# A change to a kernel

A Trainium2 kernel in raw Bass. Each change is traced through the code before it is run; then its result is given, and at the end why.

## The inputs

From the reference program:

~~~python
kernel_name = 'mk_macaron_d1_jaxref_r4_b155b3'
~~~

The reference program's inputs, by name, type and shape:

~~~text
L0_attn_x: float32 [4, 2048, 256]
L0_attn_Wq: float32 [256, 256]
L0_attn_Wk: float32 [256, 256]
L0_attn_Wv: float32 [256, 256]
L0_attn_Wr: float32 [256, 64]
L0_attn_Wo: float32 [256, 256]
L0_ffn_gate_w: float32 [8, 256]
L0_ffn_w1: float32 [8, 256, 256]
L0_ffn_w2: float32 [8, 256, 256]
~~~

## The kernel

This version passes the check below. Parts that the changes do not touch are left out, as marked.

~~~python
import concourse.bass as bass
from concourse import mybir
from contextlib import ExitStack
import numpy as np
F32 = mybir.dt.float32
BF16 = mybir.dt.bfloat16
I32 = mybir.dt.int32
ALU = mybir.AluOpType
ACT = mybir.ActivationFunctionType
AX = mybir.AxisListType
P = 128
D = 256
# ... lines 13 to 69 left out
        before = sb("before", [P, P], BF16)
# ... lines 71 to 587 left out
                    pe.wait_ge(gathered[q], (e // 2 + 1) * 16 * J)
                    for s in range(2):
                        free(1 + s)
                        for t in range(J // 2):
                            for k in range(DK):
                                last = pe.transpose(ring[1 + s][:, k, t * P:(t + 1) * P],
                                                    rows[q][:, s * (J // 2) + t, k * P:(k + 1) * P], ident[:, :])
                        last.then_inc(turned_ps, 1)
                    pe.wait_ge(idx_hi_ready, min(e + 2, NE))
                    for s in range(2):
                        pe.wait_ge(turned, e * 3 + 2 + s)
                        for f in range(FK):
                            n = 2 * s + f
                            if e >= 1 or n >= 2:
                                pe.wait_ge(h_ready, e * 4 + n - 1)
                            for k in range(DK):
                                last = pe.matmul(bank[n % 2][:, :], w1T[q][:, k, f * P:(f + 1) * P],
                                                 xeT[:, k, s * 512:(s + 1) * 512], start=(k == 0), stop=(k == DK - 1))
                            last.then_inc(h_ps, 1)
                    for j in range(J):
                        pe.wait_ge(h_ready, e * 4 + (2 if j < J // 2 else 4))
                        if e >= 1 or j >= 2:
                            pe.wait_ge(y_ready, e * J + j - 1)
                        for f in range(FK):
                            last = pe.matmul(bank[2 + j % 2][:, 0:D], hT[:, f, j * P:(j + 1) * P],
                                             w2T[q][:, f, :], start=(f == 0), stop=(f == FK - 1))
                        last.then_inc(y_ps, 1)
                for q in range(2):
                    slots(q)
                for e in range(NE):
                    expert(e)
                    if e + 2 < NE:
                        slots(e + 2)
def build_attention(nc, x, Wq, Wk, Wv, Wr, Wo, q_parts, k_parts, B):
    N = x.shape[0]
    S = N // B
    TB = S // P
    T = N // P
    H, K = 16, Wr.shape[1] // 16
    HD = D // H
    NF = HD // 2
    HK = H * K
    VW = HD + 1
    EPS = 1e-8
    HALF_SCALE = HD ** -0.25
    LIMIT = 40.0
    MAX_POS = 2048 - 1
    ROPE_BASE = 10000.0
    PARTS = 3
    KQ = 6 * HD
    KS = KQ + 2
    Q_ROWS = [(0, 3, 0), (3, 2, 0), (5, 1, 0)]
    K_ROWS = [(0, 3, 0), (3, 2, 1), (5, 1, 2)]
    CH = 4
    HALF = P // 2
    NC = TB // CH
    HEADS = B * H
    G = 2
    GP = G * P
    PB = TB // G
# ... lines 648 to 654 stand in the diff
    NH = G * H
    NEG = -1e30
    ROUND = 1.5 * 2.0 ** 23
    PI = float(np.pi)
    TWO_PI_HI = 6.28125
    TWO_PI_LO = 2.0 * PI - TWO_PI_HI
    freq = [float(f) for f in np.float32(1.0) / np.float32(ROPE_BASE) ** (np.arange(0, HD, 2, dtype=np.float32) / HD)]
    NR = sum(1 for f in freq if f * MAX_POS > 3.0)
    assert (TB, H, K, NC, HEADS, NF, NR) == (16, 16, 4, 4, T, 8, 6) and PHASES[-1][-1] == NC - 1
    visits = [(b * H + h, phase) for b in range(B) for phase in PHASES for h in range(H)]
    V = len(visits)
    units, first_unit, end_of, pieces = [], [], {}, []
    for v, (i, phase) in enumerate(visits):
        first_unit.append(len(units))
        for c in phase:
            units += [(v, c, 2 * p, 0) for p in range(2 * c)] + [(v, c, CH * c, 0), (v, c, CH * c + 2, 2)]
            end_of[len(units) - 1] = len(end_of)
        tiles = [CH * c + t for c in phase for t in range(CH)]
        pieces.append([(t, a, min(1024, (t + 1) * P - a)) for t in tiles for a in range(0, (t + 1) * P, 1024)])
    U = len(units)
    first_unit.append(U)
    block_of = [sum(1 for e in end_of if e < u) for u in (range(U))]
    piece_base = [sum(len(p) for p in pieces[:v]) for v in range(V + 1)]
    def pairs_for(v):
        i, phase = visits[v]
        return i // H * PB + (phase[-1] + 1) * CH // G
    def tiles_of(v):
        phase = visits[v][1]
        return phase[0] * CH, CH * len(phase)
    def blocks_until(pair):
        b, c = pair // PB, pair % PB * G // CH
        return 1 + max(block_of[u] for u in end_of if visits[units[u][0]][0] // H == b and units[u][1] == c)
    def place(u, n):
        v, c, j, t0 = units[u]
        if j < CH * c:
            return 0, n * 512
        return (n, n * 512) if t0 == 0 else (2 + n, n * 256)
    def width(u):
        t, at = place(u, 1)
        return at + (CH - t) * P
    NP = max(len(p) for p in pieces)
    NT = max(tiles_of(v)[1] for v in range(V))
    turns, at = [], 0
    while at < U:
        m = len(turns)
        turns.append((at, SHORT if m < N_SHORT else LONG))
        at += turns[-1][1]
    posts, free = {}, 0
    for post in range(TAIL):
        done = max(u for u in end_of if block_of[u] < blocks_until(post))
        m = max(free, min(n for n, (start, size) in enumerate(turns) if start > done))
        posts[m], free = post, m + 1
    assert len(posts) == TAIL and max(posts) < len(turns)
    def new_of(m):
        return LEAD + m if LEAD + m < TP else None
    def fin_of(m):
        return LEAD + m - 1 if LEAD + m - 1 < TP else None
    with ExitStack() as ctx:
        def sb(n, shape, dt=F32):
            return ctx.enter_context(nc.sbuf_tensor(f"at_{n}", shape, dt))
# ... lines 715 to 723 left out
        before = sb("before", [P, P])
# ... lines 725 to 775 left out
        BURST = 26
# ... lines 777 to 815 left out
        def schedule(lead, first_visit, unit, last_projections):
# ... lines 817 to 819 left out
            for m, (start, size) in enumerate(turns):
                for at in range(min(size, U - start)):
                    unit(start + at, at, size == SHORT, new_of(m), fin_of(m), posts.get(m))
# ... lines 823 to 827 left out
                held["flag"] = eng.value_load(bounded[0:1, pairs - 1:pairs], min_val=0, max_val=1)
            return held["flag"]
        with nc.Block() as block:
            @block.sync
            def _(sp):
                sp.sem_inc(s["shift_loaded"], 32)
                for w, to in ((Wq, w_in[:, :, 0:D]), (Wk, w_in[:, :, D:2 * D]), (Wv, w_all[:, :, 2 * D:3 * D]),
                              (Wr, w_all[:, :, 3 * D:]), (Wo, wo[:, :, :])):
                    sp.dma_start(to, w.rearrange("(k p) n -> p k n", p=P)).then_inc(s["w_loaded"], 16)
                sp.dma_start(xin[:, :, :], x_v[0]).then_inc(s["x_loaded"], 16)
                held = {}
                def load_head(v):
                    q, (i, phase) = v % 2, visits[v]
                    if v >= 2:
                        sp.wait_ge(s["av_done"], first_unit[v - 1] + PRIME_E)
                    sp.wait_ge(s["part_stored"], pairs_for(v) * 64)
                    q0, k1 = phase[0] * 512, (phase[-1] + 1) * 512
                    for (dst, src, rows) in ((qT, q_parts, Q_ROWS), (kT, k_parts, K_ROWS)):
                        for at, n, first in rows:
                            if src is q_parts:
                                part, s0 = src[i, :, first:first + n, q0:k1].rearrange("d a s -> a d s"), q0
                            else:
                                part, s0 = src[i, :, first, 0:k1].unsqueeze(0).to_broadcast([n, HD, k1]), 0
                            sp.dma_start(dst[q][at * HD:(at + n) * HD, s0:k1], part).then_inc(qk_loaded[q], 16)
                def load_shift(v):
                    q = v % 2
                    t0, n = tiles_of(v)
                    with sp.If(scores_bounded(sp, v, held) < 1):
                        sp.wait_ge(s["shift_ready"], v + 1)
                        for r in range(2):
                            sp.dma_start(qT[q][KQ + r:KQ + r + 1, t0 * P:(t0 + n) * P], shift[0:n, r, :]).then_inc(s["shift_loaded"], 16)
                    with sp.Else():
                        sp.sem_inc(s["shift_loaded"], 32)
                def load_x(new):
                    if new is not None and new + 1 < TP:
                        sp.wait_ge(s["xn_ready"], new + 1)
                        sp.dma_start(xin[:, :, :], x_v[new + 1]).then_inc(s["x_loaded"], 16)
                def store_parts(fin):
                    if fin is not None:
                        sp.wait_ge(s["lo_ready"], fin + 1)
                        at = (fin % PB) * GP
                        for n, dst in enumerate((q_pair, k_pair)):
                            for e in range(2):
                                sp.dma_start(dst[fin // PB, :, e, :, at:at + GP], parts[:, 2 * e + n, :, :]).then_inc(s["part_stored"], 16)
                def lead(new, fin):
                    load_x(new)
                    store_parts(fin)
                def first_visit():
                    load_head(0)
                    load_shift(0)
                    load_head(1)
                def unit(u, at, short, new, fin, post):
                    if u + 2 in first_unit and u + 2 < U:
                        load_shift(first_unit.index(u + 2))
                    if u - 1 in first_unit:
                        v = first_unit.index(u - 1) + 1
                        if 1 < v < V:
                            load_head(v)
                    if at == 0:
# ... lines 887 to 893 stand in the diff
                def load_residual(post, q):
                    if post > TAIL:
                        sp.wait_ge(s["post_summed"], post - 1)
                    elif post > 0:
                        sp.wait_ge(s["post_summed"], post)
                    sp.dma_start(xres[q], x_v[post]).then_inc(res_loaded[q], 16)
                def store_output(post, q):
                    sp.wait_ge(s["post_summed"], post + 1)
                    sp.dma_start(x_v[post], yout[q]).then_inc(out_stored[q], 16)
                def last_projections():
                    for q in range(2):
                        load_residual(TAIL + q, q)
                    for post in range(TAIL, TP):
                        store_output(post, post % 2)
                        if post + 2 < TP:
                            load_residual(post + 2, post % 2)
                schedule(lead, first_visit, unit, last_projections)
                for q in range(2):
                    sp.wait_ge(out_stored[q], (TAIL if q == 0 else 0) * 16 + (TP - TAIL) // 2 * 16)
            @block.gpsimd
            def _(pool):
                ch = Chain(pool, s["pool_step"])
                identity(pool, ch, ident[:, :])
                ch(pool.tensor_copy(ident_b[:, :], ident[:, :]))
                ch(pool.tensor_scalar(minus_b[:, :], ident[:, :], -1.0, None, ALU.mult))
                ch(pool.memset(before[:, :], 1.0))
                ch(pool.affine_select(out=before[:, :], in_=before[:, :], compare_op=ALU.is_gt, fill=0.0,
                                      base=0, pattern=[[1, P]], channel_multiplier=-1))
                for m, a in ((late_kq, 1), (late_qk, -1)):
                    ch(pool.memset(m[:, :], 0.0))
                    ch(pool.affine_select(out=m[:, :], in_=m[:, :], compare_op=ALU.is_ge, fill=NEG,
                                          base=0, pattern=[[a, P]], channel_multiplier=-a))
                ch(pool.memset(ones[:, :], 1.0))
                for f in range(NF):
                    ch(pool.memset(freq_t[:, f, :], freq[f]))
                    ch(pool.memset(cos1[:, f, :], float(np.cos(freq[f]) - 1.0)))
                    ch(pool.memset(sin1[:, f, :], float(np.sin(freq[f]))))
                ch(pool.memset(half_pi[:, :], PI / 2))
                for q in range(2):
                    ch(pool.memset(qT[q][KQ:KS, :], 0.0))
                    ch(pool.memset(kT[q][KQ:KS, :], 1.0))
                pool.memset(eps_t[:, :], EPS).then_inc(s["consts_ready"], 1)
                def weigh_values(v):
                    q, i, pairs = v % 2, visits[v][0], pairs_for(v)
                    n = sum(tiles_of(v))
                    if v >= 2:
                        pool.wait_ge(s["av_done"], first_unit[v - 1] + PRIME_E)
                    pool.wait_ge(s["p_ready"], pairs)
                    pool.wait_ge(s["vr_copied"], pairs * 2)
                    vv, pp = values_of(i)[:, 0:n, :], of_head(prob[:, :, :], i)[:, 0:n, :]
                    pool.tensor_tensor(val[q][:, 0:n, :, HD], pp, eps_t[:, :].unsqueeze(2).to_broadcast([P, n, K]),
                                       ALU.add).then_inc(s["val_ready"], 1)
                    pool.wait_ge(s["val_ready"], v * 2 + 1)
                    pool.tensor_tensor(val[q][:, 0:n, :, 0:HD], vv.unsqueeze(2).to_broadcast([P, n, K, HD]),
                                       val[q][:, 0:n, :, HD].unsqueeze(3).to_broadcast([P, n, K, HD]),
                                       ALU.mult).then_inc(s["val_ready"], 1)
                def add_up(t):
                    pool.wait_ge(s["pos_ps"], t + 1)
                    if t > 0:
                        pool.wait_ge(s["acc_ready"], t)
                    pp = of_pair(prob[:, :, :], t)
                    if t % PB == 0:
                        pool.tensor_tensor(acc[:, :], pp[:, 0, :], pp[:, 1, :], ALU.add).then_inc(s["acc_ready"], 1)
                        return
                    ch(pool.tensor_tensor(acc[:, :], acc[:, :], pp[:, 0, :], ALU.add))
                    pool.tensor_tensor(acc[:, :], acc[:, :], pp[:, 1, :], ALU.add).then_inc(s["acc_ready"], 1)
                def first_visit():
                    weigh_values(0)
                    weigh_values(1)
                def unit(u, at, short, new, fin, post):
                    if u - 2 in first_unit:
# ... lines 965 to 971 stand in the diff
            def _(act):
                act.wait_ge(s["w_loaded"], 16 * 5)
                act.wait_ge(s["consts_ready"], 1)
                act.sem_inc(s["exp_ready"], PRIME_S)
                for k in range(DK):
                    for n in range(2):
                        last = act.activation(
                            w_all[:, k, 0:2 * D].rearrange("p (e n h f) -> p n e h f", e=2, n=2, f=NF)[:, n],
                            w_in[:, k, n * D:(n + 1) * D].rearrange("p (h e f) -> p e h f", e=2, f=NF), ACT.Copy, scale=HALF_SCALE)
                last.then_inc(s["w_scaled"], 1)
                act.preload_act_table_set("natural_log_exp_and_others")
                def rsqrt(t):
                    act.wait_ge(s["var_ready"], t + 1)
                    act.activation(logv[:, :], var[:, :], ACT.Ln).then_inc(s["act_step"], 1)
                    act.wait_ge(s["act_step"], t + 1)
                    act.activation(rs0[:, :], logv[:, :], ACT.Exp, scale=-0.5).then_inc(s["rs_ready"], 1)
                def weights(u):
                    w = width(u)
                    act.wait_ge(s["s_ps"], u + 1)
                    act.wait_ge(s["av_done"], u + 1)
                    act.activation(ew[u % NE_BUF][:, 0:w], ring[u % 2][:, 0:w], ACT.Exp).then_inc(s["exp_ready"], 1)
                rsqrt(0)
                def steps(new, fin, post=None):
                    def copy_turned():
                        if new is not None:
                            act.wait_ge(s["xnT_ps"], new + 1)
                            act.activation(turned[0][:, :, :], bank(0).rearrange("p (n c) -> p n c", c=P),
                                           ACT.Copy).then_inc(s["turned_ready"], 1)
                    def copy_v_logits():
                        if new is not None:
                            act.wait_ge(s["vr_ps"], new + 1)
                            if new > 0:
                                act.wait_ge(s["p_ready"], new)
                            sv = side[:, :].rearrange("p (g c) -> p g c", g=G)
                            act.activation(logit[:, :].rearrange("p (g c) -> p g c", g=G), sv[:, :, D:D + HK],
                                           ACT.Copy).then_inc(s["vr_copied"], 1)
                            act.activation(values_of_pair(new), sv[:, :, 0:D], ACT.Copy).then_inc(s["vr_copied"], 1)
                    def copy_outputs():
                        if post is not None:
                            act.wait_ge(s["oT_ps"], post + 1)
                            act.activation(turned[1][:, :, :], bank(1).rearrange("p (n c) -> p n c", c=P),
                                           ACT.Copy).then_inc(s["oT_copied"], 1)
                    def softmax_exp():
                        if new is not None:
                            act.wait_ge(s["lg_shifted"], new + 1)
                            act.activation(lexp[:, :], logit[:, :], ACT.Exp).then_inc(s["p_exped"], 1)
                    def high_part():
                        if fin is not None:
                            act.wait_ge(s["qkT_ps"], fin + 1)
                            act.wait_ge(s["part_stored"], fin * 64)
                            act.activation(parts[:, :, 0, :], side[:, :].rearrange("p (n c) -> p n c", c=GP),
                                           ACT.Copy).then_inc(s["hi_ready"], 1)
                    def middle_part():
                        if fin is not None:
                            act.wait_ge(s["hi_off"], fin + 1)
                            act.activation(parts[:, :, 1, :], side[:, :].rearrange("p (n c) -> p n c", c=GP),
                                           ACT.Copy).then_inc(s["mid_ready"], 1)
                    def low_part():
                        if fin is not None:
                            act.wait_ge(s["mid_off"], fin + 1)
                            act.activation(parts[:, :, 2, :], side[:, :].rearrange("p (n c) -> p n c", c=GP),
                                           ACT.Copy).then_inc(s["lo_ready"], 1)
                    def square():
                        if fin is not None:
                            act.wait_ge(s["roped"], fin + 1)
                            act.activation(squares, qkr, ACT.Square).then_inc(s["squared"], 1)
                    def trig():
                        if new is not None:
                            act.wait_ge(s["angle_ready"], new + 1)
                            act.activation(cs[:, 1, :], angle[:, :], ACT.Sin)
                            act.activation(cs[:, 0, :], angle_abs, ACT.Sin, bias=half_pi[:, 0:1], scale=-1.0).then_inc(s["trig_ready"], 1)
                            act.preload_act_table_set("natural_log_exp_and_others")
                    def copy_qk():
                        if new is not None:
                            act.wait_ge(s["qk_ps"], new + 1)
                            if new > 1:
                                act.wait_ge(s["roped"], new - 1)
                            act.activation(qk[new % 2][:, :, :], side[:, :].rearrange("p (g c) -> p g c", g=G), ACT.Copy).then_inc(s["qk_copied"], 1)
                    def next_rsqrt():
                        if new is not None and new + 1 < TP:
                            rsqrt(new + 1)
                    return (copy_turned, copy_v_logits, copy_outputs, softmax_exp, square, high_part, middle_part, low_part, trig,
                            copy_qk, next_rsqrt)
                def lead(new, fin):
                    (copy_turned, copy_v_logits, copy_outputs, softmax_exp, square, high_part, middle_part, low_part, trig,
                     copy_qk, next_rsqrt) = steps(new, fin)
# ... lines 1058 to 1064 stand in the diff
                    if at in where:
                        steps(new, fin, post)[where.index(at)]()
                    weights(u)
                def last_projections():
                    for post in range(TAIL, TP):
                        q = post % 2
                        act.wait_ge(s["oT_ps"], post + 1)
                        act.activation(turned[q][:, :, :], bank(q).rearrange("p (n c) -> p n c", c=P),
                                       ACT.Copy).then_inc(s["oT_copied"], 1)
                schedule(lead, lambda: None, unit, last_projections)
            @block.vector
            def _(dve):
                ch = Chain(dve, s["dve_step"])
                held = {}
                dve.sem_inc(s["u_taken"], PRIME_U)
                dve.sem_inc(s["max_taken"], PRIME_M)
                dve.wait_ge(s["consts_ready"], 1)
                ch(dve.memset(sq_max[:, :], 0.0))
                def statistics(t):
                    dve.wait_ge(s["x_loaded"], t * 16 + 16)
                    for g in range(G):
                        ch.add(dve.bn_stats(stats[:, g, :], xin[:, g, :]))
                    ch.wait()
                    for g in range(G):
                        ch.add(dve.bn_aggr(mv[:, g, :], stats[:, g, :]))
                    ch.wait()
                    dve.tensor_scalar(var[:, :], mv[:, :, 1], LN_EPS, None, ALU.add).then_inc(s["var_ready"], 1)
                def normalise(t):
                    dve.wait_ge(s["rs_ready"], t + 1)
                    dve.wait_ge(s["var_ready"], t + 1)
                    ch(dve.tensor_tensor(rs1[:, :], rs0[:, :], rs0[:, :], ALU.mult))
                    ch(dve.tensor_tensor(rs1[:, :], rs1[:, :], var[:, :], ALU.mult))
                    ch(dve.tensor_scalar(rs1[:, :], rs1[:, :], -0.5, 1.5, ALU.mult, ALU.add))
                    ch(dve.tensor_tensor(rs1[:, :], rs1[:, :], rs0[:, :], ALU.mult))
                    if t > 0:
                        dve.wait_ge(s["xnT_ps"], t)
                    for g in range(G):
                        last = dve.tensor_scalar(xn[:, g, :], xin[:, g, :], mv[:, g, 0:1], rs1[:, g:g + 1], ALU.subtract, ALU.mult)
                    last.then_inc(s["xn_ready"], 1)
                def shift_logits(t):
                    dve.wait_ge(s["vr_copied"], t * 2 + 1)
                    lv = logit[:, :].rearrange("p (n k) -> p n k", k=K)
                    ch(dve.tensor_reduce(small[:, :], lv, AX.X, ALU.max))
                    dve.tensor_tensor(lv, lv, small[:, :].unsqueeze(2).to_broadcast([P, NH, K]), ALU.subtract).then_inc(s["lg_shifted"], 1)
                def node_softmax(t):
                    dve.wait_ge(s["p_exped"], t + 1)
                    ev = lexp[:, :].rearrange("p (n k) -> p n k", k=K)
                    ch(dve.tensor_reduce(small[:, :], ev, AX.X, ALU.add))
                    ch(dve.reciprocal(small[:, :], small[:, :]))
                    dve.tensor_tensor(of_pair(prob[:, :, :], t).rearrange("p g (h k) -> p (g h) k", k=K), ev,
                                      small[:, :].unsqueeze(2).to_broadcast([P, NH, K]), ALU.mult).then_inc(s["p_ready"], 1)
                def probabilities(t):
                    return of_pair(prob[:, :, :], t).rearrange("p g n -> p (g n)")
                def positions(t):
                    dve.wait_ge(s["pos_ps"], t + 1)
                    dve.tensor_scalar(pos[:, :], side[:, 0:NK], 0.0, float(MAX_POS), ALU.max, ALU.min).then_inc(s["pos_taken"], 1)
                    dve.wait_ge(s["pos_taken"], t + 1)
                    ch(dve.tensor_copy(pos_i[:, :], pos[:, :]))
                    ch(dve.tensor_copy(base_t[:, :], pos_i[:, :]))
                    ch(dve.tensor_tensor(over_t[:, :], base_t[:, :], pos[:, :], ALU.is_gt))
                    ch(dve.tensor_tensor(base_t[:, :], base_t[:, :], over_t[:, :], ALU.subtract))
# ... lines 1126 to 1194 left out
                    dve.wait_ge(s["av_done"], u + 1 + PRIME_E)
                    pp = of_head(prob[:, :, :], i)[:, c * CH:(c + 1) * CH, :]
                    dve.tensor_tensor(mixed[:, :, :, :], mix[n % 2][:, 0:CH * K * VW].rearrange("p (t k w) -> p t k w", t=CH, k=K),
                                      pp.unsqueeze(3).to_broadcast([P, CH, K, VW]), ALU.mult).then_inc(s["u_taken"], 1)
                    dve.wait_ge(s["u_taken"], n + 1 + PRIME_U)
                    ch(dve.tensor_reduce(summed[:, :, :], mixed[:, :, :, :].rearrange("p t k w -> p t w k"), AX.X, ALU.add))
                    ch(dve.reciprocal(recip[:, :], summed[:, :, HD]))
                    dve.tensor_tensor(outputs_of(i)[:, c * CH:(c + 1) * CH, :], summed[:, :, 0:HD],
                                      recip[:, :].unsqueeze(2).to_broadcast([P, CH, HD]), ALU.mult).then_inc(s["o_ready"], 1)
                def maxima(v):
                    for n, (t, a, w) in enumerate(pieces[v]):
                        dve.wait_ge(s["max_ps"], piece_base[v] + n + 1)
                        src = ring[n % 2][:, 0:w]
                        dve.tensor_reduce(top[:, n:n + 1], src, AX.X, ALU.max).then_inc(s["max_taken"], 1)
                    n, nt = len(pieces[v]), tiles_of(v)[1]
                    dve.wait_ge(s["max_taken"], piece_base[v + 1] + PRIME_M)
                    if n == nt:
                        dve.tensor_copy(ntop[:, 0:nt], top[:, 0:nt]).then_inc(s["max_step"], 1)
                    else:
                        two = top[:, 0:n].rearrange("p (t n) -> p t n", n=2)
                        dve.tensor_tensor(ntop[:, 0:nt], two[:, :, 0], two[:, :, 1], ALU.max).then_inc(s["max_step"], 1)
                    dve.wait_ge(s["max_step"], v * 2 + 1)
                    dve.tensor_scalar(ntop[:, 0:nt], ntop[:, 0:nt], -1.0, None, ALU.mult).then_inc(s["top_ready"], 1)
                    dve.wait_ge(s["topT_ps"], v + 1)
                    dve.wait_ge(s["shift_loaded"], v * 32 + 32)
                    dve.tensor_copy(shift[0:nt, 0, :], ring[0][0:nt, 0:P]).then_inc(s["max_step"], 1)
                    dve.wait_ge(s["max_step"], v * 2 + 2)
                    dve.tensor_tensor(shift[0:nt, 1, :], ring[0][0:nt, 0:P], shift[0:nt, 0, :], ALU.subtract).then_inc(s["shift_ready"], 1)
                def add_residual(post, q, at):
                    dve.wait_ge(s["post_ps"], post + 1)
                    count = post + 1 if post < TAIL else TAIL + (post - TAIL) // 2 + 1 if q == 0 else (post - TAIL) // 2 + 1
                    dve.wait_ge(res_loaded[q], count * 16)
                    if count > 1:
                        dve.wait_ge(out_stored[q], count * 16 - 16)
                    dve.tensor_tensor(yout[q], bank(at).rearrange("p (g d) -> p g d", g=G), xres[q], ALU.add).then_inc(s["post_summed"], 1)
                def find_maxima(v):
                    with dve.If(scores_bounded(dve, v, held) < 1):
                        maxima(v)
                    with dve.Else():
                        dve.sem_inc(s["max_ps"], len(pieces[v]))
                        dve.sem_inc(s["topT_ps"], 1)
                        dve.sem_inc(s["max_taken"], len(pieces[v]))
                        dve.sem_inc(s["max_step"], 2)
                        dve.sem_inc(s["top_ready"], 1)
                        dve.sem_inc(s["shift_ready"], 1)
                statistics(0)
                normalise(0)
                def lead(new, fin):
                    if fin is not None:
                        turn_weights()
                        rotate(fin)
                    shift_logits(new)
                    node_softmax(new)
                    positions(new)
                    statistics(new + 1)
                    angles(new)
                    normalise(new + 1)
                    if fin is not None:
                        largest_squares(fin)
# ... lines 1254 to 1261 stand in the diff
                    if u - 2 in end_of:
                        mix_nodes(u - 2)
                    where = SHORT_AT if short else LONG_AT
                    step = where.index(at) if at in where else None
                    more = new is not None and new + 1 < TP
                    if step == 0 and fin is not None:
                        turn_weights()
                        rotate(fin)
                    if step == 1 and new is not None:
                        shift_logits(new)
                    if step == 2 and new is not None:
                        node_softmax(new)
                    if step == 3 and post is not None:
                        add_residual(post, 0, 1)
                    if step == 4 and new is not None:
                        positions(new)
                    if step == 5 and new is not None:
                        angles(new)
                    if step == 6 and fin is not None:
                        largest_squares(fin)
                    if step == 7 and more:
                        statistics(new + 1)
                    if step == 8 and fin is not None:
                        bound(fin)
                    if step == 9 and new is not None:
                        node_products(new)
                        if more:
                            normalise(new + 1)
                        node_sums()
                def last_projections():
                    for post in range(TAIL, TP):
                        add_residual(post, post % 2, post % 2)
                def last_visit():
                    for u in (U - 2, U - 1):
                        if u in end_of:
                            mix_nodes(u)
                    last_projections()
                schedule(lead, lambda: find_maxima(0), unit, last_visit)
            @block.tensor
            def _(pe):
                held = {}
                pe.sem_inc(s["av_done"], PRIME_E)
                pe.wait_ge(s["consts_ready"], 1)
                pe.wait_ge(s["w_scaled"], 1)
                def scores(u):
                    v, c, j, t0 = units[u]
                    q = v % 2
                    pe.wait_ge(s["exp_ready"], u + 1)
                    for n in range(2):
                        t, at = place(u, n)
                        w = (CH - t) * P
                        late = j + n == CH * c + t
                        for h in range(0, P, HALF):
                            lastm = pe.matmul(ring[u % 2][h:h + HALF, at:at + w], kT[q][:, (j + n) * P + h:(j + n) * P + h + HALF],
                                              qT[q][:, c * 512 + t * P:(c + 1) * 512], start=True, stop=not late)
                        if late:
                            for h in range(0, P, HALF):
                                lastm = pe.matmul(ring[u % 2][h:h + HALF, at:at + P], ident_b[:, h:h + HALF], late_kq[:, :],
                                                  start=False, stop=True)
# ... lines 1321 to 1415 left out
                            pp = of_pair(prob[:, :, :], new)
                            first = new % PB == 0
                            pe.matmul(side[:, 0:NK], before[:, :], pp.rearrange("p g n -> p (g n)"), start=True, stop=False,
                                      skip_group_check=True)
                            if not first:
                                pe.wait_ge(s["acc_ready"], new)
                                for g in range(G):
                                    pe.matmul(side[:, g * HK:(g + 1) * HK], ones[:, :], acc[:, :], start=False, stop=False,
                                              skip_group_check=True)
                            pe.matmul(side[:, HK:2 * HK], ones[:, :], pp[:, 0, :], start=False, stop=True,
                                      skip_group_check=True).then_inc(s["pos_ps"], 1)
                    def turn_rotated():
                        if fin is not None:
                            pe.wait_ge(s["roped"], fin + 1)
                            if new is not None:
                                pe.wait_ge(s["pos_taken"], new + 1)
                            else:
                                pe.wait_ge(s["qk_copied"], TP)
                            if post is not None:
                                pe.wait_ge(s["post_summed"], post + 1)
                            for n in range(4):
                                for g in range(G):
                                    for h in range(0, P, HALF):
                                        at = (g * 4 + n) * P + h
                                        lastm = pe.matmul(side[h:h + HALF, n * GP + g * P:n * GP + (g + 1) * P],
                                                          qkr[:, at:at + HALF], ident[:, :],
                                                          start=(n % 2 == 0 and g == 0), stop=False, skip_group_check=True)
                            lastm.then_inc(s["qkT_ps"], 1)
                    def take_off(a):
                        for b in range(2):
                            for h in range(0, P, HALF):
                                lastm = pe.matmul(side[h:h + HALF, b * 512:(b + 1) * 512], minus_b[:, h:h + HALF],
                                                  parts[:, 2 * b:2 * b + 2, a, :], start=False, stop=True, skip_group_check=True)
                        return lastm
                    def take_high_off():
                        if fin is not None:
                            pe.wait_ge(s["hi_ready"], fin + 1)
                            take_off(0).then_inc(s["hi_off"], 1)
                    def take_middle_off():
                        if fin is not None:
                            pe.wait_ge(s["mid_ready"], fin + 1)
                            take_off(1).then_inc(s["mid_off"], 1)
                    def turn_squares():
                        if fin is not None:
                            pe.wait_ge(s["lo_ready"], fin + 1)
                            pe.wait_ge(s["sq_max_ready"], fin + 1)
                            pe.transpose(side[0:1, 0:P], sq_max[:, :], ident[:, :]).then_inc(s["sq_ps"], 1)
                    def project_qk():
                        if new is not None:
                            if early:
                                pe.wait_ge(s["vr_copied"], new * 2 + 2)
                            else:
                                pe.wait_ge(s["bounded_ready"], fin + 1)
                            project(0, 2 * D).then_inc(s["qk_ps"], 1)
                    return (turn_inputs, project_values, turn_outputs, output, sums_before, turn_rotated, take_high_off,
                            take_middle_off, turn_squares, project_qk)
                def lead(new, fin):
                    (turn_inputs, project_values, turn_outputs, output, sums_before, turn_rotated, take_high_off,
                     take_middle_off, turn_squares, project_qk) = steps(new, fin, early=True)
# ... lines 1475 to 1481 stand in the diff
                    while weighed[0] <= u:
                        weighted(weighed[0])
                        weighed[0] += 1
                def unit(u, at, short, new, fin, post):
                    if u + 2 < U:
                        if u + 2 in first_unit:
                            begin_visit(first_unit.index(u + 2))
                        scores(u + 2)
                    weigh_until(u - 1)
                    where = SHORT_AT if short else LONG_AT
                    if at in where:
                        steps(new, fin, post)[where.index(at)]()
                    if not short and (at == 0 or at >= BURST):
                        weigh_until(u)
                def project_output(q, at):
                    for g in range(G):
                        for k in range(DK):
                            for h in range(0, P, HALF):
                                lastm = pe.matmul(side[h:h + HALF, at * 512 + g * D:at * 512 + (g + 1) * D], turned[q][:, g * DK + k, h:h + HALF],
                                                  wo[:, k, :], start=(k == 0), stop=(k == DK - 1), skip_group_check=True)
                    return lastm
                def first_visit():
                    begin_visit(0)
                    for u in range(2):
                        scores(u)
                def last_projections():
                    weigh_until(U - 1)
                    def turn_output(post):
                        q = post % 2
                        pe.wait_ge(s["o_ready"], blocks_until(post))
                        pe.wait_ge(s["post_summed"], post - 1 if post > TAIL else post)
                        for g in range(G):
                            for k in range(DK):
                                lastm = pe.transpose(side[:, q * 512 + (g * DK + k) * P:q * 512 + (g * DK + k + 1) * P],
                                                     vo[:, post * G + g, k * P:(k + 1) * P], ident[:, :])
                        lastm.then_inc(s["oT_ps"], 1)
                    turn_output(TAIL)
                    for post in range(TAIL, TP):
                        if post + 1 < TP:
                            turn_output(post + 1)
                        pe.wait_ge(s["oT_copied"], post + 1)
                        project_output(post % 2, post % 2).then_inc(s["post_ps"], 1)
                schedule(lead, first_visit, unit, last_projections)
def macaron_block(nc, x, Wq, Wk, Wv, Wr, Wo, gate_w, w1, w2, out):
    B, S, _ = x.shape
    x = x.rearrange("b s d -> (b s) d")
    out = out.rearrange("b s d -> (b s) d")
    N = x.shape[0]
    heads, width = 16, Wq.shape[1] // 16
    table = nc.dram_tensor("table", [N, D + w1.shape[0]], F32).ap()
    q_parts = nc.dram_tensor("q_parts", [B * heads, width, 3, S], BF16).ap()
    k_parts = nc.dram_tensor("k_parts", [B * heads, width, 3, S], BF16).ap()
    build_ffn(nc, "ffn1", x, out, True, gate_w, w1, w2, table)
    build_attention(nc, out, Wq, Wk, Wv, Wr, Wo, q_parts, k_parts, B)
    build_ffn(nc, "ffn2", out, out, False, gate_w, w1, w2, table)
_INS = ['L0_attn_x', 'L0_attn_Wq', 'L0_attn_Wk', 'L0_attn_Wv', 'L0_attn_Wr', 'L0_attn_Wo', 'L0_ffn_gate_w', 'L0_ffn_w1', 'L0_ffn_w2']
_OUTS = [((4, 2048, 256), 'float32')]
def kernel(**inputs):
    import numpy as _np
# ... lines 1541 to 1556 left out
~~~

## The check

Each version is built for the chip and then run in the instruction-level simulator with its race detector on. The run must end, and the outputs must be finite and agree with the reference within bounds. A version can fail by a data race, a semaphore race, a deadlock, NaN or inf, wrong values, a read of memory that it has not written, or a refusal by the build. The simulator fills memory that was never written with NaN and refuses most reads of bytes that still belong to an earlier tile.

## Change 1, to the kernel above

~~~diff
--- before.py
+++ after.py
@@ -648,7 +648,7 @@
     TP = T // G
     PHASES = [(0, 1), (2, 3)]
     LEAD = 5
-    SHORT, LONG = 20, 40
+    SHORT, LONG = 24, 40
     N_SHORT = 4
     TAIL = TP - 4
     NK = G * HK
@@ -887,7 +887,7 @@
                         load_x(new)
                     if at == 2 and post is not None:
                         load_residual(post, 0)
-                    if at == (13 if short else 24):
+                    if at == (18 if short else 24):
                         store_parts(fin)
                     if at == 26 and post is not None:
                         store_output(post, 0)
@@ -965,7 +965,7 @@
                         v = first_unit.index(u - 2) + 1
                         if 1 < v < V:
                             weigh_values(v)
-                    if at == (8 if short else 14) and new is not None:
+                    if at == (10 if short else 14) and new is not None:
                         add_up(new)
                 schedule(lambda new, fin: add_up(new), first_visit, unit, lambda: None)
             @block.scalar
@@ -1058,7 +1058,7 @@
                     for step in (copy_turned, copy_v_logits, copy_qk, softmax_exp, square, high_part, middle_part, low_part,
                                  next_rsqrt, trig):
                         step()
-                SHORT_AT = (2, 3, None, 6, 8, 9, 11, 13, 16, 17, 18)
+                SHORT_AT = (3, 6, None, 8, 9, 12, 15, 18, 16, 23, 20)
                 LONG_AT = (4, 6, 10, 11, 16, 18, 20, 23, BURST + 2, BURST + 4, BURST + 6)
                 def unit(u, at, short, new, fin, post):
                     where = SHORT_AT if short else LONG_AT
@@ -1254,8 +1254,8 @@
                         bound(fin)
                     node_products(new)
                     node_sums()
-                SHORT_AT = (1, 3, 5, None, 8, 10, 11, 12, 14, 16, 17)
-                LONG_AT = (2, 5, 7, 10, 14, 17, 20, 22, 25, 30, 33)
+                SHORT_AT = (1, 6, 8, None, 10, 12, 13, 14, 20, 21)
+                LONG_AT = (2, 5, 7, 10, 14, 17, 20, 22, 25, 30)
                 def unit(u, at, short, new, fin, post):
                     if u + 2 in first_unit and u + 2 < U:
                         find_maxima(first_unit.index(u + 2))
@@ -1475,7 +1475,7 @@
                     for step in (turn_inputs, project_values, project_qk, sums_before, turn_rotated, take_high_off,
                                  take_middle_off, turn_squares):
                         step()
-                SHORT_AT = (1, 2, None, None, 7, 8, 10, 12, 13, 14)
+                SHORT_AT = (1, 4, None, None, 9, 10, 13, 16, 19, 21)
                 LONG_AT = (1, 3, 7, 9, 13, 15, 17, 20, 24, BURST)
                 weighed = [0]
                 def weigh_until(u):
~~~

### Trace

1. The hunks, in order.
   - Constants: `SHORT` goes from 20 to 24. It sizes the first `N_SHORT = 4` turns and feeds `turns`, `posts`, `new_of` and `fin_of`.
   - Sync: `store_parts(fin)` in short turns moves from 13 to 18 (`parts`, `lo_ready`, `part_stored`).
   - Pool: `add_up(new)` in short turns moves from 8 to 10 (`prob`, `acc`, `pos_ps`, `acc_ready`).
   - Scalar: a new `SHORT_AT` of 11 entries. `trig` (16) still comes before `low_part` in list terms by unit number, with `low_part` at 18; `copy_qk` is at 23 and `next_rsqrt` at 20.
   - Vector: a new `SHORT_AT` of 10 entries, and both lists lose their eleventh.
   - Tensor: a new `SHORT_AT`, with `project_qk` at 21.

2. Total units. `B = 4`, `S = 2048`, so `N = 8192`, `T = 64`, `TP = 32`, `PB = 8`, `TAIL = 28`. A phase (0,1) visit has 2 + 4 = 6 units, and a phase (2,3) visit has 6 + 8 = 14. There are 64 of each, so `U = 384 + 896 = 1280`, or 320 units a batch.

3. Turns. Formerly 4·20 = 80, and 1200/40 = 30 full long turns, which is 34 turns with nothing left over. Now 4·24 = 96 leaves 1184 = 29·40 + 24. There are again 34 turns. Turn m = 4 + n starts at 96 + 40n; turn 33 starts at 96 + 29·40 = 1256. Its recorded size is 40, but `for at in range(min(size, U - start))` gives `at` only 0 to 23. Does anything fall in turn 33 at 24 or later?

4. New and fin in turn 33. `LEAD + m = 38`, so `new` is None, and `LEAD + m - 1 = 37`, so `fin` is None. The projection steps there are empty. Only `post` matters, so `posts` has to be computed.

5. Posts by hand, using `m = max(free, first turn with start > done)`.
   - Posts 12 to 15 (batch 1, c = 2, 3): the last unit of the batch is 639, and c = 2 of its last visit ends at 631. The first start above either is 656 (n = 14), m = 18. Even with earlier posts, `free` is at most 18: posts 8 to 11 end by 415, start 416 (n = 8), m = 12 to 15. So posts 12 to 15 take 18 to 21.
   - Posts 16 to 19 (batch 2, c = 0, 1): the end is 735, start 736 is m = 20, `free` = 22, so they take 22 to 25.
   - Posts 20 to 23: the ends are 951 and 959, start 976 (n = 22) is m = 26, so they take 26 to 29.
   - Posts 24 to 27: the ends are 1051 and 1055, start 1056 is m = 28, but `free` = 30, so they take 30 to 33.

   The assertion `max(posts) < len(turns)` reads 33 < 34 and passes. Nothing at the build stops this. Post 27 lies in turn 33, the cut one.

6. Post 27 in turn 33. Sync's `load_residual(post, 0)` at 2 runs. Tensor's `LONG_AT` puts `turn_outputs` at 7 and `output` at 9; Scalar's puts `copy_outputs` at 10; Vector's step 3 is at 10. All of these are below 24, so `post_summed` can reach 28. The store is `if at == 26 and post is not None: store_output(post, 0)`. As `at` ends at 23, that store is never issued. In the passing version turn 33 had 40 units and reached 26.

7. Who needs that store? `store_output` is the only printed incrementer of `out_stored`: `.then_inc(out_stored[q], 16)`. Posts 0 to 26 each give queue 0 one increment in a full turn (m ≤ 32), so `out_stored[0]` stops at 27·16 = 432 before the tail.

   In `last_projections`, Vector calls `add_residual(28, 0, 0)`. There `count = TAIL + 0 + 1 = 29`. `dve.wait_ge(res_loaded[q], 464)` is met: 28 loads plus `load_residual(TAIL + 0, 0)`. That load waits only on `post_summed` ≥ 28, because `post > TAIL` is false for 28, and step 6 shows 28 is reached. Then comes `dve.wait_ge(out_stored[q], 29 * 16 - 16)`, which is 448. The value is 432.

8. Could a later store supply the missing 16? Sync, in `last_projections`, first calls `load_residual(29, 1)`. This waits `post_summed` ≥ 28 and passes. Then `store_output(28, 0)` waits `post_summed` ≥ 29, which Vector raises only after passing its wait for 448. Vector waits on Sync's store and Sync waits on Vector's sum, so this is a closed cycle. Tensor may finish projecting post 28, since `post_summed` ≥ 28 holds, but it cannot fill `out_stored`. The omitted lines of `schedule` cannot be read, yet the printed unit loop bounds `at`, and the store depends on `at == 26`. Even without the cycle, Sync's last wait asks for (28 + 2)·16 = 480 on queue 0, while only 464 could arrive.

9. Short turns: does the new order hang earlier? `add_up` at 10 waits `pos_ps`, raised by Tensor at 9. Tensor's `turn_rotated` at 10 waits `pos_taken`, from Vector's `positions` at 10. `high_part` at 12 feeds `take_high_off` at 13; `middle_part` at 15 feeds `take_middle_off` at 16; `low_part` at 18 feeds `turn_squares` at 19; `bound` at 20 feeds `project_qk` at 21; `copy_qk` follows at 23. Each producer's unit is no later than its consumer's, and the largest index, 23, is inside 24 units. No cycle appears in the printed waits.

10. Scalar's two inversions. `next_rsqrt` at 20 waits `var_ready`, raised by `statistics` at 14, and its `rs0` is read by `normalise` at 21 behind `rs_ready`. `trig` at 16 waits `angle_ready`, from `angles` at 12. `side` keeps its chain: `low_part` reads it behind `mid_off`, and `turn_squares` overwrites behind `lo_ready`. These close on their own semaphores.

11. Are the shortened Vector lists indexed wrongly? The printed body tests steps 0 to 9, and ten entries give indices 0 to 9. `normalise` sits inside step 9 along with `node_products`, so dropping the eleventh entry loses no work. `node_products` and `node_sums` bodies are left out, so they stay unverified.

12. Store of parts at 18. `store_parts` waits `lo_ready`, and the next `high_part` waits `part_stored` ≥ `fin * 64`, so `parts` is guarded at both ends. Sync issues in order, and a `load_head` behind it waits on `part_stored` as before.

13. Weighing. The certain fault is the missing store of post 27: the last turn shrinks to 24 units while its post needs unit 26. Vector then waits for `out_stored[0]` ≥ 448 with 432 present, and Sync waits on Vector. No printed line gives an earlier race. Output rows of post 27 would also be wrong, but the run should never end to show it. The forecast is a hang near the end of attention.

Verdict before the run: it deadlocks (chance of passing: 3 in 100).

### Result

The version deadlocked.

~~~text
DeadlockException: Deadlock detected!
simulate(): machine quiescent with 43 timeline(s) still parked — deadlock:
  core 0 I-11578: parked on SemWait { wait: SyncWait { sync_type: semaphore, id: 197, ant_name: Some("at_oT_ps"), wait_mode: sem_ge_imm, wait_value: Some(31), wait_reg: None }, receive_overhead_ns: 8 }
  core 0 I-22148: parked on SemWait { wait: SyncWait { sync_type: semaphore, id: 203, ant_name: Some("at_out_stored0"), wait_mode: sem_ge_imm, wait_value: Some(448), wait_reg: None }, receive_overhead_ns: 7 }
  core 0 I-5755: parked on SemWait { wait: SyncWait { sync_type: semaphore, id: 200, ant_name: Some("at_post_summed"), wait_mode: sem_ge_imm, wait_value: Some(29), wait_reg: None }, receive_overhead_ns: 0 }
  core 0 I-58530: parked on SemWait { wait: SyncWait { sync_type: semaphore, id: 200, ant_name: Some("at_post_summed"), wait_mode: sem_ge_imm, wait_value: Some(29), wait_reg: None }, receive_overhead_ns: 29 }
[cut]
~~~

## Trying a fix

Steps 6 to 8 found it: `at_out_stored0` parked at 448 is Vector's wait for post 28, with 432 present; `at_post_summed` parked at 29 fits Sync's tail store. The message is cut. Post 27's store must fall inside turn 33's units, 0 to 23.

~~~diff
--- before.py
+++ after.py
@@ -890,5 +890,5 @@
                     if at == (18 if short else 24):
                         store_parts(fin)
-                    if at == 26 and post is not None:
+                    if at == 23 and post is not None:
                         store_output(post, 0)
                 def load_residual(post, q):
~~~

Unit 23 exists in every turn, so post 27 is stored, `out_stored[0]` reaches 448, and the last wait of 480 can be met. Posts begin in turn 4, so short turns are untouched. In long turns the store now precedes `store_parts` at 24; its wait on `post_summed` is served by Vector at 10, which needs no later Sync work. A race hidden behind the deadlock, or in left-out lines, is the remaining risk. Chance of passing: 88 in 100.

The patched version passed the check.

The run confirms that the store at 23 ends the deadlock with outputs that agree; the patched version was not run on a chip. The patch cures the fault. It gives up the place of the store behind `store_parts` at 24, which now queues after the store's wait. Unit 23 is the last of turn 33, so no margin is left, and the assertion on `posts` still ignores the units that a turn really has.

## Why change 1 failed

The rule comes from the code: a step keyed to a unit number runs only if its turn has more units than that number, since units count from 0. The assertion on `posts` counts turns and not their units, so it accepts a post in a cut turn. Before the change, 80 + 30·40 = 1280 filled every turn exactly. A chip would hang too, since the increment is absent from the program (not run).

The trace in hindsight. Steps 5 to 8 decided it: post 27 falls in the cut turn and its store is lost.

Step 5 is false in "m = 12 to 15" for posts 8 to 11. Posts 0 to 3 take turns 4 to 7 and posts 4 to 7 take 10 to 13, so `free` is 14 and posts 8 to 11 take 14 to 17. Later posts are unaffected.

Step 1 is false in two details. `new_of` and `fin_of` use only `LEAD`, `TP` and `m`, not `SHORT`. `trig` does not "still" come before `low_part`, since the old list had `low_part` at 13 and `trig` at 16. Step 8 is false in "first calls `load_residual(29, 1)`": the loop calls `load_residual(28, 0)` before it. None of these touches the verdict.

Steps 8 and 11 noted left-out lines, the rest of `schedule` and the bodies of `node_products` and `node_sums`. The failing run bears out the first. The patched version keeps the shortened Vector lists and passes, which supports step 11 without showing those bodies.

To carry over. When a turn length, the number of units or a step's unit number changes in a schedule that cuts its last turn with `min(size, U - start)`, recount that turn's units and check that every step keyed to a unit number, stores included, still falls inside it for the work assigned there.
